# A change to a kernel

A Trainium2 kernel in raw Bass. Each change is traced through the code before it is run; then its result is given, and at the end why.

## The inputs

From the reference program:

~~~python
kernel_name = 'mk_flamingo_gated_d1_seqx_r8_348f5e'
~~~

The reference program's inputs, by name, type and shape:

~~~text
x: float32 [8, 128, 256]
ctx_2048: float32 [8, 128, 256]
g_xattn: float32 [1]
g_ffn: float32 [1]
L0_xattn_ssm_kernel: float32 [16, 256]
L0_xattn_D: float32 [16]
L0_ffn_router_w: float32 [256, 8]
L0_ffn_router_b: float32 [8]
L0_ffn_expert_w: float32 [8, 256, 256]
L0_ffn_expert_b: float32 [8, 256]
L0_ffn_out_w: float32 [256, 256]
L0_ffn_out_b: float32 [256]
~~~

## The kernel

This version passes the check below. Parts that the changes do not touch are left out, as marked.

~~~python
from contextlib import ExitStack
import concourse.bass as bass
from concourse import mybir
F32 = mybir.dt.float32
F32R = mybir.dt.float32r
U32 = mybir.dt.uint32
ALU = mybir.AluOpType
ACT = mybir.ActivationFunctionType
P = 128
HD = 8
HB = HD // 2
EPS = 1e-5
RING = 4
SLOTS = 8
RAW = 4
LOADS = 4
TOEP = ((0, 1), (1, 3), (4, 4), (8, 4), (12, 4))
BY_VECTOR = (0, 8, 13, 15, 18, 23, 24, 28, 30)
HALVED_BY_DVE, HALVED_BY_POOL = (1, 2, 3, 4, 5), (6, 7)
WARM_UP = (12, 1, 6, 1, 5, 5)
SUMS = (16, 18, 19, 21)
HALVES = (15, 15, 17)
ZTS = (27, 29, 30, 31)
ROUTER_SPLIT = 27
X_SCALES, X1_SCALES = 13, 27
ROUTER_REL = 15
WREL = (16, 18, 24, 29)
LATE_SUMS = (1, 2, 3, 4)
LATE_SPLIT = 5
LATE_ZTS = (10, 10, 12, 12)
LATE_ROUTE = 13
MIXED = (13, 15, 19, 21, 23, 25, 29)
PROJECTED = 5
def flamingo_kernel(nc, x, ctx_in, g_xattn, g_ffn, ssm_kernel, ssm_d, router_w, router_b, expert_w, expert_b,
                    out_w, out_b, out):
    B, S, L = x.shape
    H = ssm_kernel.shape[0]
    E = expert_w.shape[0]
    C = L // P
    G = 2
    BG = B // G
    CB = C * BG
    NP = HD * HD - HB * HB
    NPU = HB * HD
    BL = B // LOADS
    EP = E // 2
    assert S == P and H * HD == P and L == C * P and C == 2 and E * 4 * L * 4 <= 16 * 2048
    with ExitStack() as stack:
        def sb(name, shape, dt=F32):
            return stack.enter_context(nc.sbuf_tensor(name, shape, dt))
        def sem(name):
            return stack.enter_context(nc.semaphore(name))
# ... lines 53 to 71 left out
        obias = sb("obias", [P, L])
# ... lines 73 to 79 left out
        tgains = sb("tgains", [P, 2])
        halfg = sb("halfg", [P, 2])
# ... lines 82 to 85 left out
        sumsq = sb("sumsq", [P, 2 * B])
        vareps = sb("vareps", [P, 2 * B])
        rstd = sb("rstd", [P, 2 * B])
        shift = sb("shift", [P, 2 * B])
        qscale = sb("qscale", [P, B])
        junk = sb("junk", [P, 2 * L])
        lg = sb("lg", [P, BG * E])
        top = sb("top", [P, BG * 8])
        topi = sb("topi", [P, BG * 8], U32)
        topf = sb("topf", [P, BG * 2])
        gap = sb("gap", [P, BG])
        tgap = sb("tgap", [P, BG])
        gate2 = sb("gate2", [P, 2 * BG])
        eids = sb("eids", [P, E])
        hit = sb("hit", [P, 2 * BG * E])
        gates_t = sb("gates_t", [P, B * E])
        scratch = nc.dram_tensor("kpad_dram", [H, L + P], F32, kind="Internal").ap()
        xv = x_t[:, :].rearrange("p (b l) -> p b l", b=B)
        cv = ctx_t[:, :].rearrange("p (b l) -> p b l", b=B)
        qv = q_t[:, :].rearrange("p (b l) -> p b l", b=B)
        ctxT = ctxT_t[:, :].rearrange("p (g c b n) -> p g c b n", g=G, c=C, b=BG)
# ... lines 107 to 122 left out
        ow_hi = ow_hi_t[:, :].rearrange("p (c n) -> p c n", c=C)
        ow_lo = ow_lo_t[:, :].rearrange("p (c n) -> p c n", c=C)
        ow = ow_t[:, :].rearrange("p (c n) -> p c n", c=C)
        last_mixT = zq_t[:, 0:C * P]
        lgT_sb = qT_t[0:E, 0:BG * P]
        rw = rw_t[:, :].rearrange("p (c n) -> p c n", c=C)
        lgv = lg[:, :].rearrange("p (b e) -> p b e", b=BG)
        topv = top[:, :].rearrange("p (b e) -> p b e", b=BG)
        topiv = topi[:, :].rearrange("p (b e) -> p b e", b=BG)
        topfv = topf[:, :].rearrange("p (b k) -> p b k", b=BG)
        hitv = hit[:, :].rearrange("p (k b e) -> p k b e", k=2, b=BG)
        gates = gates_t[:, :].rearrange("p (b e) -> p b e", b=B)
        mvv = mv[:, :].rearrange("p (b k) -> p b k", k=2)
        ring = [stack.enter_context(nc.psum_tensor(f"ring{i}", [P, 512], F32)) for i in range(RING)]
        red = [stack.enter_context(nc.psum_tensor(f"red{i}", [P, 512], F32)) for i in range(2)]
        zbank = stack.enter_context(nc.psum_tensor("zbank", [P, 512], F32))
        obank = stack.enter_context(nc.psum_tensor("obank", [P, 512], F32))
        zbanks = (zbank, red[1])
        taps_in = sem("taps_in")
        scratch_written = sem("scratch_written")
        gains_in = sem("gains_in")
        context_in = [sem(f"context_in{i}") for i in range(LOADS)]
        x_in = [sem(f"x_in{i}") for i in range(LOADS)]
        toeplitz_in = [sem(f"toeplitz_in{i}") for i in range(len(TOEP))]
        router_in = sem("router_in")
# ... lines 148 to 152 left out
        out_bias_in = sem("out_bias_in")
# ... lines 154 to 174 left out
        logit_rows_ready = sem("logit_rows_ready")
        experts_ready = sem("experts_ready")
        mixture_transposed = sem("mixture_transposed")
        projected = sem("projected")
        tanh_ready = sem("tanh_ready")
# ... lines 180 to 183 left out
        late_queries_ready = sem("late_queries_ready")
        z_ready = sem("z_ready")
        z_high_ready = sem("z_high_ready")
        weights_high_ready = sem("weights_high_ready")
        out_weights_high_ready = sem("out_weights_high_ready")
        logits_evacuated = sem("logits_evacuated")
        logit_rows_evacuated = sem("logit_rows_evacuated")
        gap_tanh_ready = sem("gap_tanh_ready")
        gelu_ready = sem("gelu_ready")
        mixture_high_ready = sem("mixture_high_ready")
        taps_reversed = sem("taps_reversed")
        dve_products_ready = sem("dve_products_ready")
        dve_halved = sem("dve_halved")
        row_stats_ready = sem("row_stats_ready")
        moments_ready = sem("moments_ready")
        first_variances_ready = sem("first_variances_ready")
        first_query_scales_ready = sem("first_query_scales_ready")
        first_queries_ready = sem("first_queries_ready")
        dve_queries_evacuated = sem("dve_queries_evacuated")
        read_out = sem("read_out")
        x1_ready = sem("x1_ready")
        z_low_ready = sem("z_low_ready")
        router_split_ready = sem("router_split_ready")
        gain_terms_ready = sem("gain_terms_ready")
        tops_ready = sem("tops_ready")
        gap_ready = sem("gap_ready")
        indices_ready = sem("indices_ready")
        gate_pair_ready = sem("gate_pair_ready")
        hits_ready = sem("hits_ready")
        gates_ready = sem("gates_ready")
        mixed_in = sem("mixed_in")
        out_weights_low_ready = sem("out_weights_low_ready")
# ... lines 216 to 218 left out
        BLOCKS = [(b, k) for k in range(EP) for b in range(BG)] + [(b, k) for b in range(BG, B) for k in range(EP)]
        def due(schedule, n):
            return [i for i, at in enumerate(schedule) if at == n]
        def added(b, k):
            return 2 * BLOCKS.index((b, k)) + 2
        def rows(src, b0, n):
            return src[b0:b0 + n].rearrange("b s l -> s b l")
        def load(eng, dst, src, done, i):
            eng.dma_start(dst[:, BL * i:BL * (i + 1), :], rows(src, BL * i, BL)).then_inc(done[i], 16)
        def everywhere(src, offset, n):
            return bass.AP(src.tensor, offset, [[0, P], [1, n]])
        def backwards(tensor, width, offset):
            return bass.AP(tensor, offset + P - 1, [[width, P], [P, C], [-1, P]])
        def raw_weights(sp, e):
            if e >= RAW:
                sp.wait_ge(weights_high_ready, e - RAW + 1)
                sp.wait_ge(weights_low_ready, e - RAW + 1)
            sp.dma_start(raw[:, e % RAW], expert_w[e].rearrange("(c p) n -> p c n", c=C)).then_inc(weights_in[e], 16)
        def raw_bias(sp, e):
            sp.wait_ge(weights_in[e], 16)
            sp.dma_start(raw[P - 1:P, e % RAW, 1, :], expert_b[e:e + 1, :]).then_inc(bias_in[e], 16)
        @block.sync
        def _(sp):
# ... lines 242 to 257 left out
            sp.dma_start(rwlast[:, :], everywhere(router_w, (L - 1) * E, E)).then_inc(router_in, 16)
            sp.dma_start(obias[:, :], everywhere(out_b, 0, L)).then_inc(out_bias_in, 16)
            sp.dma_start(ow, out_w.rearrange("(c p) n -> p c n", c=C)).then_inc(out_weights_in, 16)
            sp.wait_ge(router_in, 32)
# ... lines 262 to 276 left out
        def by_vector(n):
            return n in BY_VECTOR
        def products(eng, n, done):
# ... lines 280 to 291 left out
            eng.tensor_tensor(dst[:, :, NPU:NP].rearrange("p a (i j) -> p a i j", i=HB),
                              upper.unsqueeze(3).to_broadcast([P, CB, HB, HB]),
                              upper.unsqueeze(2).to_broadcast([P, CB, HB, HB]), ALU.mult).then_inc(done, 1)
        def halve_sum(eng, b, done):
            eng.wait_ge(read_out, (b // BG + 1) * H)
            terms = zq[:, b // BG, :, :, :].rearrange("p (c b) i n -> p c b (i n)", c=C)[:, :, b % BG, :]
            eng.tensor_tensor(terms[:, :, 0:HB * P], terms[:, :, 0:HB * P], terms[:, :, HB * P:HD * P],
                              ALU.add).then_inc(done, 1)
        @block.gpsimd
        def _(pool):
            def inverse_std(n):
                pool.tensor_tensor(rstd[:, BG * n:BG * (n + 1)], vareps[:, BG * n:BG * (n + 1)], neghalf[:, :],
                                   ALU.pow).then_inc(inverse_std_ready, 1)
            def scales(n):
                own = slice(BG * n, BG * (n + 1))
                pool.wait_ge(squares_ready, BG * n)
                pool.tensor_scalar(vareps[:, own], sumsq[:, own], 1.0 / L, EPS, ALU.mult,
                                   ALU.add).then_inc(variances_ready, 1)
                pool.wait_ge(variances_ready, n)
                inverse_std(n)
                pool.wait_ge(inverse_std_ready, n + 1)
                scale = rstd[:, own]
                if n == 1:
                    pool.wait_ge(tanh_ready, 1)
                    scale = qscale[:, own]
                    pool.tensor_scalar(scale, rstd[:, own], tgains[:, 0:1], None,
                                       ALU.mult).then_inc(late_query_scales_ready, 1)
                    pool.wait_ge(late_query_scales_ready, 1)
                pool.tensor_tensor(shift[:, own], negmean[:, own], scale, ALU.mult).then_inc(shifts_ready, 1)
            def relative(e):
                if e == 0:
                    pool.wait_ge(last_rows_in, 16)
                pool.wait_ge(bias_in[e], 16)
                r = e % RAW
                pool.tensor_tensor(raw[:, r, 0, :], raw[:, r, 0, :], wlast[:, e, :], ALU.subtract)
                pool.tensor_tensor(raw[0:P - 1, r, 1, :], raw[0:P - 1, r, 1, :], wlast[0:P - 1, e, :],
                                   ALU.subtract).then_inc(weights_relative, 1)
            def weights_low(e):
                pool.wait_ge(weights_high_ready, e + 1)
                pool.tensor_tensor(w_lo[:, :, e, :], raw[:, e % RAW], w_hi[:, :, e, :].bitcast(F32),
                                   ALU.subtract).then_inc(weights_low_ready, 1)
            pool.memset(kpad[:, L:L + P], 0.0).then_inc(constants_ready, 1)
            pool.memset(ident[:, :], 0.0).then_inc(zeroed, 1)
# ... lines 335 to 341 left out
            for n in range(2 * H):
# ... lines 343 to 349 left out
                if n == ROUTER_REL:
                    pool.wait_ge(router_bias_in, 16)
                    pool.tensor_tensor(rw[:, 0], rw[:, 0], rwlast[:, :], ALU.subtract)
                    pool.tensor_tensor(rw[0:P - 1, 1], rw[0:P - 1, 1], rwlast[0:P - 1, :],
                                       ALU.subtract).then_inc(router_relative, 1)
                for i in due(WREL, n):
                    relative(i)
# ... lines 357 to 371 left out
                relative(e)
            scales(3)
            for e in range(first + 2, E):
                weights_low(e)
            for b in range(B):
                if b == 0:
                    pool.wait_ge(gain_terms_ready, 3)
                pool.wait_ge(z_ready, b + 1)
                pool.tensor_tensor(xv[:, b, :], xv[:, b, :], obias[:, :], ALU.add).then_inc(bias_added, 1)
        @block.scalar
        def _(act):
            act.preload_act_table(ACT.Gelu_apprx_tanh)
            for i in range(2):
# ... lines 385 to 389 left out
            def evacuate(dst, banks, ready, done, i):
                act.wait_ge(ready, i + 1)
                g, k = divmod(i, BG // BL)
                act.activation(dst[:, g, :, BL * k:BL * (k + 1), :].rearrange("p c b n -> p c (b n)"),
                               banks[i % 2][:, :].rearrange("p (c n) -> p c n", c=C), ACT.Copy).then_inc(done, 1)
            def statistics(n):
                b, calls = n % B, n - BG
                if n >= B:
                    act.wait_ge(x1_ready, b + 1)
                elif b % BL == 0:
                    act.wait_ge(x_in[b // BL], 16)
                act.activation(junk[:, 0:L], xv[:, b, :], ACT.Identity, scale=-1.0 / L,
                               accum_out=negmean[:, n:n + 1]).then_inc(means_ready, 1)
                act.wait_ge(means_ready, calls + 1)
                if calls:
                    act.wait_ge(squares_ready, calls)
                act.activation(junk[:, L:2 * L], xv[:, b, :], ACT.Square, bias=negmean[:, n:n + 1],
                               accum_out=sumsq[:, n:n + 1]).then_inc(squares_ready, 1)
            def queries(i):
                act.wait_ge(shifts_ready, 1)
                for b in range(BL * i, BL * (i + 1)):
                    act.activation(backwards(q_t, B * L, b * L), xv[:, b, :].rearrange("p (c n) -> p c n", c=C),
                                   ACT.Identity, scale=qscale[:, b:b + 1],
                                   bias=shift[:, b:b + 1]).then_inc(late_queries_ready, 1)
            def split_weights(e):
                act.wait_ge(weights_relative, e + 1)
                act.activation(w_hi[:, :, e, :], raw[:, e % RAW], ACT.Copy).then_inc(weights_high_ready, 1)
            def projection_high():
                act.wait_ge(out_weights_in, 16)
                act.activation(ow_hi_t[:, :], ow_t[:, :], ACT.Copy).then_inc(out_weights_high_ready, 1)
            def normalise(b):
                if b % BG == 0:
                    act.wait_ge(shifts_ready, 2 + b // BG)
                    act.wait_ge(ones_ready, 1)
                act.activation(qv[:, b, 0:L - 1], xv[:, b, 0:L - 1], ACT.Identity, scale=rstd[:, B + b:B + b + 1],
                               bias=shift[:, B + b:B + b + 1]).then_inc(z_ready, 1)
            def z_high(b):
                act.wait_ge(zT_ready, b + 1)
                act.activation(zT_hi[:, b].rearrange("p c n -> p (c n)"), zbanks[b % 2][:, 0:L],
                               ACT.Copy).then_inc(z_high_ready, 1)
            def route(g):
                act.wait_ge(logits_ready, g + 1)
                act.activation(lgT_sb[:, :], red[0][0:E, :], ACT.Copy).then_inc(logits_evacuated, 1)
            def route_columns(g):
                act.wait_ge(logit_rows_ready, g + 1)
                if g:
                    act.wait_ge(gates_ready, g)
                act.activation(lg[:, :], red[1][:, 0:BG * E], ACT.Copy).then_inc(logit_rows_evacuated, 1)
            def route_gap(g):
                act.wait_ge(gap_ready, g + 1)
                act.activation(tgap[:, :], gap[:, :], ACT.Tanh, scale=0.5).then_inc(gap_tanh_ready, 1)
            def activate(n):
                for e, m in ((0, 1), (1, 1)) if n == len(BLOCKS) - 1 else ((0, 2),):
                    act.wait_ge(experts_ready, n + e + 1)
                    y = ring[(n + e) % RING][:, 0:L * m]
                    act.activation(y, y, ACT.Gelu_apprx_tanh).then_inc(gelu_ready, 1)
            def mixed(b):
                act.wait_ge(mixture_transposed, b + 1)
                if b >= 2:
                    act.wait_ge(projected, b - 1)
                act.activation(mixT_hi[:, b % 2], obank[:, 0:C * P], ACT.Copy).then_inc(mixture_high_ready, 1)
            for i in range(2):
                evacuate(ctxT, red, context_transposed, context_evacuated, i)
            act.wait_ge(gains_in, 32)
            act.activation(tgains[:, :], gains[:, :], ACT.Tanh).then_inc(tanh_ready, 1)
            for i in range(2, LOADS):
                evacuate(ctxT, red, context_transposed, context_evacuated, i)
            evacuate(qT, (zbank, obank), queries_transposed, act_queries_evacuated, 0)
            for b in range(BG, B):
                statistics(b)
            for i in range(2, LOADS):
                queries(i)
# ... lines 462 to 472 left out
            for b in range(BG):
                z_high(b)
                if b + 2 < BG:
                    normalise(b + 2)
                if b == 1:
                    split_weights(3)
            projection_high()
            for j, (b, k) in enumerate(BLOCKS):
                activate(j)
                for i in due(LATE_SUMS[1:], j):
                    statistics(B + BG + i + 1)
                if j == LATE_SPLIT:
                    for e in range(len(WREL) + 2, E):
                        split_weights(e)
                if j == 0:
                    route(0)
                    split_weights(len(WREL))
                if j == 1:
                    split_weights(len(WREL) + 1)
                    route_columns(0)
                    statistics(B + BG)
                    route_gap(0)
                if j == LATE_ZTS[0] - 2:
                    normalise(BG)
                    normalise(BG + 1)
                if j == LATE_ZTS[0] - 1:
                    normalise(BG + 2)
                    normalise(BG + 3)
                for i in due(LATE_ZTS, j):
                    z_high(BG + i)
                if j == LATE_ROUTE:
                    route(1)
                if j == LATE_ROUTE + 1:
                    route_columns(1)
                if j == LATE_ROUTE + 2:
                    route_gap(1)
                for i in due(MIXED, j):
                    mixed(i)
            act.wait_ge(mixture_transposed, B)
            act.activation(last_mixT[:, 0:P], obank[:, 0:P], ACT.Copy).then_inc(mixture_high_ready, 1)
        @block.tensor
        def _(pe):
            pe.wait_ge(identity_ready, 1)
            def warm_up(n, bank):
                for _ in range(n):
                    pe.transpose(bank[:, 0:P], ident[:, :], ident[:, :])
            def transposed(src, banks, produced, i):
                for c in range(C):
                    for b in range(BL):
                        last = pe.transpose(banks[i % 2][:, P * (BL * c + b):P * (BL * c + b + 1)],
                                            src[:, BL * i + b, P * c:P * (c + 1)], ident[:, :])
                last.then_inc(produced, 1)
            def context(i):
                pe.wait_ge(context_in[i], 16)
                if i >= 2:
                    pe.wait_ge(context_evacuated, i - 1)
                transposed(cv, red, context_transposed, i)
            def queries(i):
                if i < 2:
                    pe.wait_ge(first_queries_ready, BL * (i + 1))
                else:
                    pe.wait_ge(late_queries_ready, BL * (i - 1))
                if i == 2:
                    pe.wait_ge(act_queries_evacuated, 1)
                if i == 3:
                    pe.wait_ge(dve_queries_evacuated, 1)
                transposed(qv, (zbank, obank), queries_transposed, i)
            def ring_free(n):
                last = n - RING
                if last >= 2 * H:
                    pe.wait_ge(mixed_in, 2 * (last - 2 * H + 1))
                elif last >= 0:
                    pe.wait_ge(read_out, last + 1)
            def convolve(n):
                g, h = divmod(n, H)
# ... lines 548 to 562 left out
            def sum_channels(b):
                g = b // BG
                if b % BG == 0:
                    pe.wait_ge(read_out, (g + 1) * H)
                if b >= 2:
                    pe.wait_ge(x1_ready, b - 1)
                if b == BG:
                    pe.wait_ge(logits_evacuated, 1)
                if b == BG + 1:
                    pe.wait_ge(logit_rows_evacuated, 1)
                n = HD
                if b in HALVED_BY_DVE:
                    pe.wait_ge(dve_halved, HALVED_BY_DVE.index(b) + 1)
                    n = HB
                if b in HALVED_BY_POOL:
                    pe.wait_ge(pool_halved, HALVED_BY_POOL.index(b) + 1)
                    n = HB
                for c in range(C):
                    for i in range(n):
                        last = pe.matmul(red[b % 2][:, P * c:P * (c + 1)], zq[:, g, BG * c + b % BG, i, :], ident[:, :],
                                         is_transpose=True, start=(i == 0), stop=(i == n - 1))
                last.then_inc(summed, 1)
            def z_transposed(b):
                pe.wait_ge(z_ready, b + 1)
                if b >= 2:
                    pe.wait_ge(z_low_ready, b - 1)
                for c in range(C):
                    last = pe.transpose(zbanks[b % 2][:, P * c:P * (c + 1)], qv[:, b, P * c:P * (c + 1)], ident[:, :])
                last.then_inc(zT_ready, 1)
            def route_logits(g):
                pe.wait_ge(router_split_ready, 2)
                pe.wait_ge(z_low_ready, BG * (g + 1))
                pe.wait_ge(x1_ready, BG * (g + 1))
                own = slice(BG * g, BG * (g + 1))
                for c in range(C):
                    for n, (w, z) in enumerate(((rw_hi, zT_hi), (rw_hi, zT_lo), (rw_lo, zT_hi))):
                        last = pe.matmul(red[0][0:E, :], w[:, E * c:E * (c + 1)], z[:, own, c, :],
                                         start=(c == 0 and n == 0), stop=(c == C - 1 and n == 2))
                last.then_inc(logits_ready, 1)
            def route_rows(g):
                pe.wait_ge(logits_evacuated, g + 1)
                for b in range(BG):
                    last = pe.transpose(red[1][:, E * b:E * (b + 1)], lgT_sb[:, P * b:P * (b + 1)], ident[0:E, 0:E])
                last.then_inc(logit_rows_ready, 1)
            def experts(n, b, k):
                ring_free(2 * H + n)
                h = ring[n % RING]
                if b == 0:
                    pe.wait_ge(weights_low_ready, 2 * k + 2)
                for e, m in ((0, 1), (1, 1)) if n == len(BLOCKS) - 1 else ((0, 2),):
                    if e:
                        h = ring[(n + 1) % RING]
                        pe.wait_ge(mixed_in, 2 * (n + 2 - RING))
                    y = h[:, 0:L * m]
                    for c in range(C):
                        hi, lo = zT_hi[:, b, c, :], zT_lo[:, b, c, :]
                        whi = w_hi[:, c, 2 * k + e:2 * k + e + m, :].rearrange("p e n -> p (e n)")
                        wlo = w_lo[:, c, 2 * k + e:2 * k + e + m, :].rearrange("p e n -> p (e n)")
                        pe.matmul(y, hi, whi, start=(c == 0), stop=False)
                        pe.matmul(y, hi, wlo, start=False, stop=False)
                        last = pe.matmul(y, lo, whi, start=False, stop=(c == C - 1))
                    last.then_inc(experts_ready, 1)
            def mix_transposed(b):
                pe.wait_ge(mixed_in, added(b, EP - 1))
                if b:
                    pe.wait_ge(mixture_low_ready, b)
                else:
                    pe.wait_ge(act_queries_evacuated, LOADS - 1)
                for c in range(C):
                    last = pe.transpose(obank[:, P * c:P * (c + 1)], mix[:, b % BG, P * c:P * (c + 1)], ident[:, :])
                last.then_inc(mixture_transposed, 1)
            def last_mixture():
                pe.wait_ge(mixture_low_ready, B - 1)
                for c in range(C):
                    pe.wait_ge(mixed_in, 2 * len(BLOCKS) + c)
                    pe.transpose((obank, red[1])[c][:, 0:P], mix[:, (B - 1) % BG, P * c:P * (c + 1)],
                                 ident[:, :]).then_inc(mixture_transposed, 1)
                pe.wait_ge(y_ready, B - 1)
                pe.wait_ge(mixture_high_ready, B)
                pe.matmul(zbank[:, 0:L], last_mixT[:, 0:P], ow[:, 0, :], start=True, stop=False)
                pe.wait_ge(mixture_low_ready, B)
                pe.matmul(zbank[:, 0:L], last_mixT[:, P:2 * P], ow[:, 1, :], start=False,
                          stop=True).then_inc(projected, 1)
            def project(b):
                if b == 0:
                    pe.wait_ge(out_weights_low_ready, 1)
                if b:
                    pe.wait_ge(y_ready, b)
                pe.wait_ge(mixture_low_ready, b + 1)
                for c in range(C):
                    hi, lo = mixT_hi[:, b % 2, P * c:P * (c + 1)], mixT_lo[:, b % 2, P * c:P * (c + 1)]
                    pe.matmul(zbank[:, 0:L], hi, ow_hi[:, c, :], start=(c == 0), stop=False)
                    pe.matmul(zbank[:, 0:L], hi, ow_lo[:, c, :], start=False, stop=False)
                    last = pe.matmul(zbank[:, 0:L], lo, ow_hi[:, c, :], start=False, stop=(c == C - 1))
                last.then_inc(projected, 1)
            warm_up(WARM_UP[0], ring[RING - 1])
            for i in range(LOADS):
# ... lines 660 to 668 left out
                if n == 15:
                    queries(3)
                for i in due(SUMS, n):
                    sum_channels(i)
                for i in due(ZTS, n):
                    z_transposed(i)
            for j, (b, k) in enumerate(BLOCKS):
                experts(j, b, k)
                for i in due(LATE_SUMS, j):
                    sum_channels(BG + i)
                for i in due(LATE_ZTS, j):
                    z_transposed(BG + i)
                if j == 0:
                    route_logits(0)
                if j == 1:
                    route_rows(0)
                if j == LATE_ROUTE:
                    route_logits(1)
                if j == LATE_ROUTE + 1:
                    route_rows(1)
                for i in due(MIXED, j - PROJECTED):
# ... lines 690 to 696 left out
        def _(dve):
            def statistics(b):
                dve.bn_stats(stats[:, 6 * b:6 * (b + 1)], xv[:, b, :]).then_inc(row_stats_ready, 1)
                dve.wait_ge(row_stats_ready, b + 1)
                dve.bn_aggr(mvv[:, b, :], stats[:, 6 * b:6 * (b + 1)]).then_inc(moments_ready, 1)
            def query_scales():
                dve.wait_ge(inverse_std_ready, 1)
                dve.wait_ge(tanh_ready, 1)
                dve.tensor_scalar(qscale[:, 0:BG], rstd[:, 0:BG], tgains[:, 0:1], None,
                                  ALU.mult).then_inc(first_query_scales_ready, 1)
            def evacuate_queries():
                dve.wait_ge(queries_transposed, 2)
                dve.tensor_copy(qT[:, 0, :, BL:BG, :].rearrange("p c b n -> p c (b n)"),
                                obank[:, :].rearrange("p (c n) -> p c n", c=C)).then_inc(dve_queries_evacuated, 1)
            def queries(i):
                dve.wait_ge(first_query_scales_ready, 1)
                for b in range(BL * i, BL * (i + 1)):
                    dve.tensor_scalar(backwards(q_t, B * L, b * L), xv[:, b, :].rearrange("p (c n) -> p c n", c=C),
                                      mvv[:, b, 0:1], qscale[:, b:b + 1], ALU.subtract,
                                      ALU.mult).then_inc(first_queries_ready, 1)
            def query_products(n):
                g, h = divmod(n, H)
# ... lines 719 to 731 left out
                dve.tensor_tensor(dst[:, :, HB:HD, 0:HB], rows_lo[:, :, :, HB:HD].rearrange("p a i j -> p a j i"), q_hi,
                                  ALU.mult).then_inc(read_out, 1)
            def residual(b):
                dve.wait_ge(summed, b + 1)
                row = xv[:, b, :].rearrange("p (c n) -> p c n", c=C)
                dve.tensor_tensor(row, backwards(red[b % 2], 512, 0), row, ALU.add).then_inc(x1_ready, 1)
            def z_low(b):
                dve.wait_ge(z_high_ready, b + 1)
                dve.tensor_tensor(zT_lo[:, b].rearrange("p c n -> p (c n)"), zbanks[b % 2][:, 0:L],
                                  zT_hi[:, b].rearrange("p c n -> p (c n)").bitcast(F32),
                                  ALU.subtract).then_inc(z_low_ready, 1)
            def projection_low():
                dve.wait_ge(out_weights_high_ready, 1)
                dve.tensor_tensor(ow_lo_t[:, :], ow_t[:, :], ow_hi_t[:, :].bitcast(F32),
                                  ALU.subtract).then_inc(out_weights_low_ready, 1)
            def mix_low(b):
                dve.wait_ge(mixture_high_ready, b + 1)
                dve.tensor_tensor(mixT_lo[:, b % 2], obank[:, 0:C * P], mixT_hi[:, b % 2].bitcast(F32),
                                  ALU.subtract).then_inc(mixture_low_ready, 1)
            def router_split():
                dve.wait_ge(router_relative, 1)
                dve.tensor_copy(rw_hi[:, :], rw_t[:, :]).then_inc(router_split_ready, 1)
                dve.wait_ge(router_split_ready, 1)
                dve.tensor_tensor(rw_lo[:, :], rw_t[:, :], rw_hi[:, :].bitcast(F32),
                                  ALU.subtract).then_inc(router_split_ready, 1)
            def choose(g):
                dve.wait_ge(logit_rows_evacuated, g + 1)
                for b in range(BG):
                    dve.max(topv[:, b, :], lgv[:, b, :]).then_inc(tops_ready, 1)
                dve.wait_ge(tops_ready, BG * (g + 1))
                if g:
                    dve.wait_ge(gap_tanh_ready, g)
                dve.tensor_tensor(gap[:, :], topv[:, :, 0], topv[:, :, 1], ALU.subtract).then_inc(gap_ready, 1)
                for b in range(BG):
                    last = dve.max_index(topiv[:, b, :], topv[:, b, :], lgv[:, b, :])
                last.then_inc(indices_ready, 1)
                dve.wait_ge(indices_ready, 2 * g + 1)
                dve.tensor_copy(topfv, topiv[:, :, 0:2]).then_inc(indices_ready, 1)
            def weigh(g):
                dve.wait_ge(gap_tanh_ready, g + 1)
                dve.wait_ge(gain_terms_ready, 2)
                dve.tensor_scalar(gate2[:, 0:BG], tgap[:, :], halfg[:, 0:1], halfg[:, 0:1], ALU.mult,
                                  ALU.add).then_inc(gate_pair_ready, 1)
                dve.tensor_scalar(gate2[:, BG:2 * BG], tgap[:, :], halfg[:, 1:2], halfg[:, 0:1], ALU.mult,
                                  ALU.add).then_inc(gate_pair_ready, 1)
                dve.wait_ge(indices_ready, 2 * g + 2)
                for k in range(2):
                    dve.tensor_tensor(hitv[:, k], eids[:, :].unsqueeze(1).to_broadcast([P, BG, E]),
                                      topfv[:, :, k:k + 1].to_broadcast([P, BG, E]),
                                      ALU.is_equal).then_inc(hits_ready, 1)
                dve.wait_ge(gate_pair_ready, 2 * g + 2)
                dve.wait_ge(hits_ready, 4 * g + 2)
                for k in range(2):
                    dve.tensor_tensor(hitv[:, k], hitv[:, k],
                                      gate2[:, BG * k:BG * (k + 1)].unsqueeze(2).to_broadcast([P, BG, E]),
                                      ALU.mult).then_inc(hits_ready, 1)
                dve.wait_ge(hits_ready, 4 * g + 4)
                dve.tensor_tensor(gates[:, BG * g:BG * (g + 1), :], hitv[:, 0], hitv[:, 1],
                                  ALU.add).then_inc(gates_ready, 1)
            def accumulate(n, b, k):
                dve.wait_ge(gelu_ready, n + 1)
                if k == 0 and b % BG == 0:
                    dve.wait_ge(gates_ready, b // BG + 1)
                if k == 0 and b >= BG:
                    dve.wait_ge(mixture_transposed, b - BG + 1)
                acc = mix[:, b % BG, :]
                for e in range(2):
                    gate = gates[:, b, 2 * k + e:2 * k + e + 1]
                    if n == len(BLOCKS) - 1 and e == 1:
                        dve.wait_ge(gelu_ready, n + 2)
                        dve.wait_ge(mixed_in, 2 * n + 1)
                        for c in range(C):
                            half = acc[:, P * c:P * (c + 1)]
                            dve.scalar_tensor_tensor(out=half, in0=ring[(n + 1) % RING][:, P * c:P * (c + 1)],
                                                     scalar=gate, in1=half, op0=ALU.mult, op1=ALU.add).then_inc(mixed_in, 1)
                    elif k == 0 and e == 0:
                        dve.tensor_scalar(acc, ring[n % RING][:, 0:L], gate, None, ALU.mult).then_inc(mixed_in, 1)
                    else:
                        dve.wait_ge(mixed_in, 2 * n + 1 if e else added(b, k - 1))
                        dve.scalar_tensor_tensor(out=acc, in0=ring[n % RING][:, L * e:L * (e + 1)], scalar=gate,
                                                 in1=acc, op0=ALU.mult, op1=ALU.add).then_inc(mixed_in, 1)
            def finish(b):
                dve.wait_ge(projected, b + 1)
                dve.wait_ge(bias_added, b + 1)
                dve.tensor_tensor(xv[:, b, :], zbank[:, 0:L], xv[:, b, :], ALU.add).then_inc(y_ready, 1)
            dve.wait_ge(taps_in, 32)
            dve.tensor_copy(kpad[:, 0:L - 1], bass.AP(mix_t, L - 1, [[BG * L, H], [-1, L - 1]]))
            dve.tensor_tensor(kpad[:, L - 1:L], taps[:, 0:1], dcol[:, :], ALU.add).then_inc(taps_reversed, 1)
            for b in range(BG):
                if b % BL == 0:
                    dve.wait_ge(x_in[b // BL], 16)
                statistics(b)
            dve.wait_ge(moments_ready, BG)
            dve.tensor_scalar(vareps[:, 0:BG], mvv[:, :, 1], EPS, None, ALU.add).then_inc(first_variances_ready, 1)
            products(dve, 0, dve_products_ready)
            query_scales()
# ... lines 828 to 838 left out
                for i in due(SUMS, n - 1):
                    residual(i)
                for i in due(ZTS, n):
                    z_low(i)
            for b in HALVED_BY_DVE[len(HALVES):]:
                halve_sum(dve, b, dve_halved)
            projection_low()
            dve.tensor_scalar(halfg[:, 0:1], tgains[:, 1:2], 0.5, None, ALU.mult).then_inc(gain_terms_ready, 1)
            dve.tensor_scalar(halfg[:, 1:2], tgains[:, 1:2], -0.5, None, ALU.mult).then_inc(gain_terms_ready, 1)
            dve.wait_ge(out_bias_in, 16)
            dve.tensor_scalar(obias[:, :], obias[:, :], tgains[:, 1:2], None, ALU.mult).then_inc(gain_terms_ready, 1)
            residual(BG)
            choose(0)
            weigh(0)
            for j, (b, k) in enumerate(BLOCKS):
                for i in due(LATE_SUMS[1:], j):
                    residual(BG + i + 1)
                for i in due(LATE_ZTS, j):
                    z_low(BG + i)
                accumulate(j, b, k)
                if j == LATE_ROUTE + 1:
                    choose(1)
# ... lines 861 to 867 left out
            dve.wait_ge(mixture_transposed, B + 1)
            dve.tensor_copy(last_mixT[:, P:2 * P], red[1][:, 0:P]).then_inc(mixture_low_ready, 1)
            finish(B - 1)
_INS = ["x", "ctx_2048", "g_xattn", "g_ffn", "L0_xattn_ssm_kernel", "L0_xattn_D", "L0_ffn_router_w", "L0_ffn_router_b",
        "L0_ffn_expert_w", "L0_ffn_expert_b", "L0_ffn_out_w", "L0_ffn_out_b"]
def kernel(**inputs):
# ... lines 874 to 879 left out
    for name in _INS:
        a = _np.ascontiguousarray(inputs[name])
        arrays[f"in_{name}"] = a
        args.append(nc.dram_tensor(f"in_{name}", a.shape, _mybir.dt.from_np(a.dtype), kind="ExternalInput").ap())
    shape = inputs["x"].shape
    args.append(nc.dram_tensor("out_0", shape, _mybir.dt.float32, kind="ExternalOutput").ap())
# ... lines 886 to 889 left out
~~~

## The check

Each version is built for the chip and then run in the instruction-level simulator with its race detector on. The run must end, and the outputs must be finite and agree with the reference within bounds. A version can fail by a data race, a semaphore race, a deadlock, NaN or inf, wrong values, a read of memory that it has not written, or a refusal by the build. The simulator fills memory that was never written with NaN and refuses most reads of bytes that still belong to an earlier tile. The race detector takes semaphore waits and drains, with what follows from them, as order. Queue order serves between TensorE's matmuls and transposes, except in the row-tile case below; on another engine it does not order a compute instruction's write after an earlier compute instruction's read, whatever the distance. It also counts as data races, when nothing orders them, two engines on one PSUM bank and 32-partition quadrant, reads included; two matmuls from different row tiles of one tiling mode into one bank and quadrant; and two Pool instructions in which different Q7 cores both read or both write the same 16 partitions, the cores being counted from each operand's start partition. A wait on an engine's compute instruction covers its earlier compute instructions. Most reads of SBUF or PSUM bytes last written under another tensor's name are refused, padding included.

## Change 1, to the kernel above

~~~diff
--- before.py
+++ after.py
@@ -29,6 +29,7 @@
 LATE_SPLIT = 5
 LATE_ZTS = (10, 10, 12, 12)
 LATE_ROUTE = 13
+PROJECTION_SPLIT = 6
 MIXED = (13, 15, 19, 21, 23, 25, 29)
 PROJECTED = 5
 def flamingo_kernel(nc, x, ctx_in, g_xattn, g_ffn, ssm_kernel, ssm_d, router_w, router_b, expert_w, expert_b,
@@ -89,15 +90,13 @@
         shift = sb("shift", [P, 2 * B])
         qscale = sb("qscale", [P, B])
         junk = sb("junk", [P, 2 * L])
-        lg = sb("lg", [P, BG * E])
+        topi = sb("topi", [P, BG * 8], U32)
         top = sb("top", [P, BG * 8])
-        topi = sb("topi", [P, BG * 8], U32)
-        topf = sb("topf", [P, BG * 2])
         gap = sb("gap", [P, BG])
         tgap = sb("tgap", [P, BG])
         gate2 = sb("gate2", [P, 2 * BG])
         eids = sb("eids", [P, E])
-        hit = sb("hit", [P, 2 * BG * E])
+        lesser_t = sb("lesser_t", [P, BG * E])
         gates_t = sb("gates_t", [P, B * E])
         scratch = nc.dram_tensor("kpad_dram", [H, L + P], F32, kind="Internal").ap()
         xv = x_t[:, :].rearrange("p (b l) -> p b l", b=B)
@@ -126,11 +125,9 @@
         last_mixT = zq_t[:, 0:C * P]
         lgT_sb = qT_t[0:E, 0:BG * P]
         rw = rw_t[:, :].rearrange("p (c n) -> p c n", c=C)
-        lgv = lg[:, :].rearrange("p (b e) -> p b e", b=BG)
-        topv = top[:, :].rearrange("p (b e) -> p b e", b=BG)
         topiv = topi[:, :].rearrange("p (b e) -> p b e", b=BG)
-        topfv = topf[:, :].rearrange("p (b k) -> p b k", b=BG)
-        hitv = hit[:, :].rearrange("p (k b e) -> p k b e", k=2, b=BG)
+        tops = top[:, :].rearrange("p (b e) -> p b e", b=BG)
+        lesser = lesser_t[:, :].rearrange("p (b e) -> p b e", b=BG)
         gates = gates_t[:, :].rearrange("p (b e) -> p b e", b=B)
         mvv = mv[:, :].rearrange("p (b k) -> p b k", k=2)
         ring = [stack.enter_context(nc.psum_tensor(f"ring{i}", [P, 512], F32)) for i in range(RING)]
@@ -138,6 +135,11 @@
         zbank = stack.enter_context(nc.psum_tensor("zbank", [P, 512], F32))
         obank = stack.enter_context(nc.psum_tensor("obank", [P, 512], F32))
         zbanks = (zbank, red[1])
+        lgv = red[1][:, 0:BG * E].rearrange("p (b e) -> p b e", b=BG)
+        routing = obank[:, C * P:2 * C * P]
+        topv = routing[:, 0:BG * 8].rearrange("p (b e) -> p b e", b=BG)
+        topfv = routing[:, BG * 8:BG * 10].rearrange("p (k b) -> p k b", k=2)
+        hitv = routing[:, BG * 10:BG * 10 + 2 * BG * E].rearrange("p (k b e) -> p k b e", k=2, b=BG)
         taps_in = sem("taps_in")
         scratch_written = sem("scratch_written")
         gains_in = sem("gains_in")
@@ -187,8 +189,9 @@
         weights_high_ready = sem("weights_high_ready")
         out_weights_high_ready = sem("out_weights_high_ready")
         logits_evacuated = sem("logits_evacuated")
-        logit_rows_evacuated = sem("logit_rows_evacuated")
         gap_tanh_ready = sem("gap_tanh_ready")
+        half_gains_ready = sem("half_gains_ready")
+        bias_scaled = sem("bias_scaled")
         gelu_ready = sem("gelu_ready")
         mixture_high_ready = sem("mixture_high_ready")
         taps_reversed = sem("taps_reversed")
@@ -204,8 +207,8 @@
         x1_ready = sem("x1_ready")
         z_low_ready = sem("z_low_ready")
         router_split_ready = sem("router_split_ready")
-        gain_terms_ready = sem("gain_terms_ready")
         tops_ready = sem("tops_ready")
+        tops_copied = sem("tops_copied")
         gap_ready = sem("gap_ready")
         indices_ready = sem("indices_ready")
         gate_pair_ready = sem("gate_pair_ready")
@@ -375,7 +378,7 @@
                 weights_low(e)
             for b in range(B):
                 if b == 0:
-                    pool.wait_ge(gain_terms_ready, 3)
+                    pool.wait_ge(bias_scaled, 1)
                 pool.wait_ge(z_ready, b + 1)
                 pool.tensor_tensor(xv[:, b, :], xv[:, b, :], obias[:, :], ALU.add).then_inc(bias_added, 1)
         @block.scalar
@@ -430,14 +433,23 @@
             def route(g):
                 act.wait_ge(logits_ready, g + 1)
                 act.activation(lgT_sb[:, :], red[0][0:E, :], ACT.Copy).then_inc(logits_evacuated, 1)
-            def route_columns(g):
-                act.wait_ge(logit_rows_ready, g + 1)
+            def half_gains():
+                act.wait_ge(tanh_ready, 1)
+                act.activation(halfg[:, 0:1], tgains[:, 1:2], ACT.Copy, scale=0.5).then_inc(half_gains_ready, 1)
+                act.activation(halfg[:, 1:2], tgains[:, 1:2], ACT.Copy, scale=-0.5).then_inc(half_gains_ready, 1)
+            def scale_bias():
+                act.wait_ge(out_bias_in, 16)
+                act.activation(obias[:, :], obias[:, :], ACT.Identity, scale=tgains[:, 1:2]).then_inc(bias_scaled, 1)
+            def route_gates(g):
+                act.wait_ge(gap_ready, g + 1)
+                act.activation(tgap[:, :], gap[:, :], ACT.Tanh, scale=0.5).then_inc(gap_tanh_ready, 1)
+                act.wait_ge(gap_tanh_ready, g + 1)
+                act.wait_ge(half_gains_ready, 2)
                 if g:
                     act.wait_ge(gates_ready, g)
-                act.activation(lg[:, :], red[1][:, 0:BG * E], ACT.Copy).then_inc(logit_rows_evacuated, 1)
-            def route_gap(g):
-                act.wait_ge(gap_ready, g + 1)
-                act.activation(tgap[:, :], gap[:, :], ACT.Tanh, scale=0.5).then_inc(gap_tanh_ready, 1)
+                for k in range(2):
+                    act.activation(gate2[:, BG * k:BG * (k + 1)], tgap[:, :], ACT.Identity, scale=halfg[:, k:k + 1],
+                                   bias=halfg[:, 0:1]).then_inc(gate_pair_ready, 1)
             def activate(n):
                 for e, m in ((0, 1), (1, 1)) if n == len(BLOCKS) - 1 else ((0, 2),):
                     act.wait_ge(experts_ready, n + e + 1)
@@ -452,6 +464,7 @@
                 evacuate(ctxT, red, context_transposed, context_evacuated, i)
             act.wait_ge(gains_in, 32)
             act.activation(tgains[:, :], gains[:, :], ACT.Tanh).then_inc(tanh_ready, 1)
+            half_gains()
             for i in range(2, LOADS):
                 evacuate(ctxT, red, context_transposed, context_evacuated, i)
             evacuate(qT, (zbank, obank), queries_transposed, act_queries_evacuated, 0)
@@ -476,6 +489,8 @@
                     normalise(b + 2)
                 if b == 1:
                     split_weights(3)
+            route(0)
+            scale_bias()
             projection_high()
             for j, (b, k) in enumerate(BLOCKS):
                 activate(j)
@@ -485,13 +500,11 @@
                     for e in range(len(WREL) + 2, E):
                         split_weights(e)
                 if j == 0:
-                    route(0)
                     split_weights(len(WREL))
                 if j == 1:
+                    route_gates(0)
                     split_weights(len(WREL) + 1)
-                    route_columns(0)
                     statistics(B + BG)
-                    route_gap(0)
                 if j == LATE_ZTS[0] - 2:
                     normalise(BG)
                     normalise(BG + 1)
@@ -502,10 +515,8 @@
                     z_high(BG + i)
                 if j == LATE_ROUTE:
                     route(1)
-                if j == LATE_ROUTE + 1:
-                    route_columns(1)
                 if j == LATE_ROUTE + 2:
-                    route_gap(1)
+                    route_gates(1)
                 for i in due(MIXED, j):
                     mixed(i)
             act.wait_ge(mixture_transposed, B)
@@ -569,7 +580,7 @@
                 if b == BG:
                     pe.wait_ge(logits_evacuated, 1)
                 if b == BG + 1:
-                    pe.wait_ge(logit_rows_evacuated, 1)
+                    pe.wait_ge(indices_ready, 1)
                 n = HD
                 if b in HALVED_BY_DVE:
                     pe.wait_ge(dve_halved, HALVED_BY_DVE.index(b) + 1)
@@ -672,6 +683,7 @@
                     sum_channels(i)
                 for i in due(ZTS, n):
                     z_transposed(i)
+            route_logits(0)
             for j, (b, k) in enumerate(BLOCKS):
                 experts(j, b, k)
                 for i in due(LATE_SUMS, j):
@@ -679,8 +691,6 @@
                 for i in due(LATE_ZTS, j):
                     z_transposed(BG + i)
                 if j == 0:
-                    route_logits(0)
-                if j == 1:
                     route_rows(0)
                 if j == LATE_ROUTE:
                     route_logits(1)
@@ -755,38 +765,33 @@
                 dve.tensor_tensor(rw_lo[:, :], rw_t[:, :], rw_hi[:, :].bitcast(F32),
                                   ALU.subtract).then_inc(router_split_ready, 1)
             def choose(g):
-                dve.wait_ge(logit_rows_evacuated, g + 1)
+                dve.wait_ge(logit_rows_ready, g + 1)
                 for b in range(BG):
                     dve.max(topv[:, b, :], lgv[:, b, :]).then_inc(tops_ready, 1)
                 dve.wait_ge(tops_ready, BG * (g + 1))
+                dve.tensor_copy(tops, topv).then_inc(tops_copied, 1)
+                dve.wait_ge(tops_copied, g + 1)
                 if g:
                     dve.wait_ge(gap_tanh_ready, g)
-                dve.tensor_tensor(gap[:, :], topv[:, :, 0], topv[:, :, 1], ALU.subtract).then_inc(gap_ready, 1)
+                dve.tensor_tensor(gap[:, :], topv[:, :, 0], tops[:, :, 1], ALU.subtract).then_inc(gap_ready, 1)
                 for b in range(BG):
-                    last = dve.max_index(topiv[:, b, :], topv[:, b, :], lgv[:, b, :])
+                    last = dve.max_index(topiv[:, b, :], tops[:, b, :], lgv[:, b, :])
                 last.then_inc(indices_ready, 1)
-                dve.wait_ge(indices_ready, 2 * g + 1)
-                dve.tensor_copy(topfv, topiv[:, :, 0:2]).then_inc(indices_ready, 1)
+                dve.wait_ge(indices_ready, 3 * g + 1)
+                dve.tensor_copy(topfv.rearrange("p k b -> p b k"), topiv[:, :, 0:2]).then_inc(indices_ready, 1)
+                dve.wait_ge(indices_ready, 3 * g + 2)
+                dve.tensor_tensor(hitv, eids[:, :].unsqueeze(1).unsqueeze(1).to_broadcast([P, 2, BG, E]),
+                                  topfv.unsqueeze(3).to_broadcast([P, 2, BG, E]),
+                                  ALU.is_equal).then_inc(indices_ready, 1)
             def weigh(g):
-                dve.wait_ge(gap_tanh_ready, g + 1)
-                dve.wait_ge(gain_terms_ready, 2)
-                dve.tensor_scalar(gate2[:, 0:BG], tgap[:, :], halfg[:, 0:1], halfg[:, 0:1], ALU.mult,
-                                  ALU.add).then_inc(gate_pair_ready, 1)
-                dve.tensor_scalar(gate2[:, BG:2 * BG], tgap[:, :], halfg[:, 1:2], halfg[:, 0:1], ALU.mult,
-                                  ALU.add).then_inc(gate_pair_ready, 1)
-                dve.wait_ge(indices_ready, 2 * g + 2)
-                for k in range(2):
-                    dve.tensor_tensor(hitv[:, k], eids[:, :].unsqueeze(1).to_broadcast([P, BG, E]),
-                                      topfv[:, :, k:k + 1].to_broadcast([P, BG, E]),
-                                      ALU.is_equal).then_inc(hits_ready, 1)
                 dve.wait_ge(gate_pair_ready, 2 * g + 2)
-                dve.wait_ge(hits_ready, 4 * g + 2)
-                for k in range(2):
-                    dve.tensor_tensor(hitv[:, k], hitv[:, k],
+                dve.wait_ge(indices_ready, 3 * g + 3)
+                for k, weighed in enumerate((hitv[:, 0], lesser)):
+                    dve.tensor_tensor(weighed, hitv[:, k],
                                       gate2[:, BG * k:BG * (k + 1)].unsqueeze(2).to_broadcast([P, BG, E]),
                                       ALU.mult).then_inc(hits_ready, 1)
-                dve.wait_ge(hits_ready, 4 * g + 4)
-                dve.tensor_tensor(gates[:, BG * g:BG * (g + 1), :], hitv[:, 0], hitv[:, 1],
+                dve.wait_ge(hits_ready, 2 * g + 2)
+                dve.tensor_tensor(gates[:, BG * g:BG * (g + 1), :], hitv[:, 0], lesser,
                                   ALU.add).then_inc(gates_ready, 1)
             def accumulate(n, b, k):
                 dve.wait_ge(gelu_ready, n + 1)
@@ -842,15 +847,13 @@
                     z_low(i)
             for b in HALVED_BY_DVE[len(HALVES):]:
                 halve_sum(dve, b, dve_halved)
-            projection_low()
-            dve.tensor_scalar(halfg[:, 0:1], tgains[:, 1:2], 0.5, None, ALU.mult).then_inc(gain_terms_ready, 1)
-            dve.tensor_scalar(halfg[:, 1:2], tgains[:, 1:2], -0.5, None, ALU.mult).then_inc(gain_terms_ready, 1)
-            dve.wait_ge(out_bias_in, 16)
-            dve.tensor_scalar(obias[:, :], obias[:, :], tgains[:, 1:2], None, ALU.mult).then_inc(gain_terms_ready, 1)
-            residual(BG)
             choose(0)
             weigh(0)
             for j, (b, k) in enumerate(BLOCKS):
+                if j == LATE_SUMS[0]:
+                    residual(BG)
+                if j == PROJECTION_SPLIT:
+                    projection_low()
                 for i in due(LATE_SUMS[1:], j):
                     residual(BG + i + 1)
                 for i in due(LATE_ZTS, j):
~~~

### Trace

1. Hunks in order.
- `PROJECTION_SPLIT = 6` is added.
- `lg`, `topf` and `hit` leave SBUF. `topi` moves and `lesser_t` [P, BG*E] is new.
- The views `lgv`, `topv`, `topfv` and `hitv` are redefined over PSUM. `lgv` is `red[1]`; `routing` is columns `C*P` to `2*C*P` of `obank`. `tops` views the SBUF `top`.
- Semaphores: `logit_rows_evacuated` and `gain_terms_ready` go; `half_gains_ready`, `bias_scaled` and `tops_copied` arrive.
- Pool waits `bias_scaled`.
- ACT gains `half_gains`, `scale_bias` and `route_gates`; `route(0)` moves before the blocks; `route_columns` goes.
- PE: `sum_channels(BG + 1)` waits `indices_ready` 1; `route_logits(0)` precedes the blocks and `route_rows(0)` goes to j = 0.
- DVE: `choose` and `weigh` are rewritten, `residual(BG)` moves to j = 1 and `projection_low` to j = 6.

2. Sizes. `LOADS` 4 with pairs and the eight-entry schedules give B = 8 and BG = 4. The assert bounds E by 8, and `due` reaching block 29 fits 32 blocks, so EP = 4. `routing` needs 32 + 8 + 64 = 104 columns of 256, at `obank` 256 to 359. Transposes and queries use other columns or earlier times, so no bytes overlap the mixture in columns 0 to 255. Bank conflicts remain to be examined.

3. Are the PSUM operands legal? `gap` takes `topv` from PSUM and `tops` from SBUF. `hitv` takes `eids` from SBUF and `topfv` from PSUM. The last add takes `hitv[:, 0]` and the SBUF `lesser`. The Trainium skill's PSUM page allows one PSUM tensor input to a VectorE instruction and 4-byte writes; every one of these fits, and no Pool instruction gets PSUM.

4. Same-engine order in `choose` and `weigh`. `tops_ready` 4(g+1), `tops_copied` g+1, `indices_ready` 3g+1, 3g+2, 3g+3 and `hits_ready` 2g+2 match one, one, three and two increments per group. For g = 1 these are 8, 2, 4, 5, 6 and 4. Rewriting `hitv` and `lesser` in group 1 follows the wait on `gates_ready` 1 in `accumulate`. `gap` waits `gap_tanh_ready` 1. `tgap` is rewritten after `gap_ready` 2, and DVE reached that after `weigh(0)` waited `gate_pair_ready` 2. These close.

5. Is `red[1]` safe in group 0? `route_logits(0)` waits `z_low_ready` 4 and `x1_ready` 4, which covers readers of both red banks. `route_rows(0)` follows on PE and waits `logits_evacuated` 1. The next writer, `sum_channels(5)`, waits `indices_ready` 1, raised by the last `max_index`, the last reader of `lgv`. That read is closed.

6. Could the moved waits hang? PE issues `route_logits(0)`, `experts(0)`, `route_rows(0)`, with only ACT's `route(0)` between. DVE's `choose(0)` gets its rows, and ACT at j = 1 gets `gap_ready` 1 and returns `gate_pair_ready` 2. DVE then accumulates block 0 and meets `residual(4)` at j = 1. PE supplies it after `experts(1)`, with `x1_ready` 3 and `logits_evacuated` 1 already there. ACT's `statistics(B + BG)` follows. No cycle appears.

7. The ACT moves. `half_gains` waits `tanh_ready`; `scale_bias` waits `out_bias_in` 16 and Pool waits `bias_scaled`. `route_gates` waits `half_gains_ready` 2 and its own tanh. `projection_low` at j = 6 precedes the earliest projection at 13 + 5 = 18. All written before read.

8. `obank` in group 0. Its last query evacuation is ACT's, before the `z_high` instructions that DVE's `z_low` waited on. The next PE write, `mix_transposed(0)`, waits `mixed_in` 26 (`BLOCKS.index((0, 3))` is 12), which lies after `weigh(0)` on DVE. Closed.

9. `obank` in group 1, `choose(1)` at j = 14. Does ACT's `mixed(0)`, at j = 13, still read the bank? `accumulate(14)` waits `gelu_ready` 15, from `activate(14)`, which follows `mixed(0)` on ACT. So `mixed(0)`, and the transpose it waited for, are behind `choose(1)`.

10. What holds `mix_transposed(1)` back? It waits `mixed_in` `added(1, 3)` = 2*13+2 = 28, met by block 13, before `choose(1)`. Its other wait is `mixture_low_ready` 1, from `mix_low(0)`. Its PE call and the calls of `mix_low` and `weigh(1)` are among lines left out. The ring cannot supply the order: `experts(19)` needs only block 15, and `experts(20)` needs block 16, whose gelu sits behind ACT's `mixed(1)` at j = 15, which itself needs this transpose. So the transpose must be issued before that point.

11. `weigh(1)` must precede `accumulate(16)`, which waits `gates_ready` 2, and follows `route_gates(1)` at ACT's j = 15. ACT's j = 15 body then goes straight from `route_gates(1)` to `mixed(1)`, whose only wait is `mixture_transposed` 2 (no `projected` wait for b = 1). It reads `obank[:, 0:C * P]`. DVE's `weigh(1)` starts on `gate_pair_ready` 4 from that same `route_gates(1)`, and reads and writes `hitv` in `obank`. None of the waits added in `weigh` concerns the mixture.

12. So the sole possible order is through `mix_low(0)`. If it follows ACT's slot, block 13 on DVE, then `mixture_low_ready` 1 is up before `choose(1)`. PE can write `obank` columns 0 to 255 while `dve.max`, the copies and `weigh(1)` use columns 256 up. The skill's PSUM page says collisions go by bank and quadrant, disjoint columns included. Only a `mix_low(0)` issued after `weigh(1)` would prevent it; no printed line shows that, and the printed schedule pairs `MIXED` with block 13.

13. Weighing. Handshakes, counts, operands and group 0 hold. The exposed place is group 1's routing scratch in `obank`, shared with `mix_transposed(1)` and `mixed(1)` without a printed wait. The forecast is a PSUM bank race between DVE and PE or ACT around blocks 14 and 15, with doubt left only by the unprinted position of `mix_low(0)`.

Verdict before the run: it fails with a data race (chance of passing: 20 in 100).

### Result

The version failed with a data race.

~~~text
PsumBankConflict: PSUM bank conflict (core 0): DVE WRITE(obank) and the earlier PE WRITE(obank) both use PSUM bank 7, partitions 0-31, and nothing orders them: the earlier instruction is PE instruction #361 and engine DVE is only synchronized with PE instructions through #353.
Prior Instruction I-1036 :  PE Matmult out=[dt.float32@obank_set+128:[[512, 128], [1, 128]]] in=[dt.float32@ident_set:[[128, 128], [1, 128]], dt.float32@mix_t_set+384:[[1024, 128], [1, 128]]] start_tensor_calc=True stop_tensor_calc=True is_transpose=True tile_size=(128, 128) tile_position=(0, 0)  update:S[mixture_transposed]++1
Current Instruction I-1584 : DVE Max wait:S[logit_rows_ready]>=2 out=[dt.float32@obank_set+256:[[512, 128], [1, 8]]] in=[dt.float32@red1_set:[[512, 128], [1, 8]]]  update:S[tops_ready]++1
~~~

## Trying a fix

Step 12 found it: mix_t+384 marks PE #361 as mix_transposed(1), c = 1, while choose(1)'s max writes obank+256 in bank 7. `routing` fits red[1] columns 256 to 359, idle there after route_rows(1); group 0 then needs sum_channels(5) to wait for gates_ready 1.

~~~diff
--- before.py
+++ after.py
@@ -137,5 +137,5 @@
         zbanks = (zbank, red[1])
         lgv = red[1][:, 0:BG * E].rearrange("p (b e) -> p b e", b=BG)
-        routing = obank[:, C * P:2 * C * P]
+        routing = red[1][:, C * P:2 * C * P]
         topv = routing[:, 0:BG * 8].rearrange("p (b e) -> p b e", b=BG)
         topfv = routing[:, BG * 8:BG * 10].rearrange("p (k b) -> p k b", k=2)
@@ -581,5 +581,5 @@
                     pe.wait_ge(logits_evacuated, 1)
                 if b == BG + 1:
-                    pe.wait_ge(indices_ready, 1)
+                    pe.wait_ge(gates_ready, 1)
                 n = HD
                 if b in HALVED_BY_DVE:
~~~

DVE routing leaves obank. In group 0, gates_ready 1 precedes PE's next red[1] write; weigh(0) needs only experts(1), issued earlier, so no cycle appears. In group 1, logit_rows_ready 2 covers earlier users and last_mixture waits mixed_in 65, after weigh(1). Columns 256 to 359 miss sums and logits. Operand sources stay legal. Left-out users of red[1] or a second hidden fault are the remaining risk. Chance of passing: 88 in 100.

The patched version passed the check.

The run confirms that routing in `red[1]`, with `gates_ready` 1 held by `sum_channels(5)`, passes; the patched version was not run on a chip, and neither hunk was tested alone. The patch cures the fault and gives up the overlap of `sum_channels(5)` with `weigh(0)`. "weigh(0) needs only experts(1)" is false: through `gap_ready` 1 it also needs `route_rows(0)`, likewise issued before that wait.

## Why change 1 failed

The deciding rule, in the message and on the Trainium skill's PSUM page, goes by bank and quadrant, not address. By that page a real overlap raises `PSUM_COLLISION`, even on disjoint columns, and colliding VectorE writes are mostly dropped; on a chip such an overlap could spoil the routing results (not run). The original kernel kept these results in SBUF.

The trace in hindsight. Steps 10 to 12 decided it: they reached this exact pair, `mix_transposed(1)` against `choose(1)`, through 2*13+2 = 28.

Step 2 is loose in "the eight-entry schedules": no printed schedule has eight entries, though `SUMS` and `LATE_SUMS`, four each, cover eight rows together, so B = 8 stands.

Step 4 is false in "one, one, three and two increments per group": `tops_ready` takes four; its thresholds 4 and 8 stand. Step 10, "The ring cannot supply the order", and step 12, "the sole possible order", overclaim: `experts(19)` waits `mixed_in` 32, and `accumulate(15)` follows `choose(1)`, so a transpose issued after `experts(19)` would come behind `choose(1)`. A transpose issued before `route_rows(1)` would be ordered too, by `choose(1)`'s wait for `logit_rows_ready` 2. The call's place is left out.

Step 12 rested on the unprinted place of `mix_low(0)`; the message shows no order held. The second pair that the trace named, `mixed(1)` against `weigh(1)`, is not reported by the message and cannot arise in the patched version, whose scratch is in `red[1]`.

To carry over. When scratch moves into unused columns of a PSUM bank, list the other engines' accesses to that bank in the same quadrants, and check that waits, direct or through other engines, order each of them against the new accesses, because the conflict goes by bank and quadrant and not by columns.
